# A change to a kernel

A Trainium2 kernel in raw Bass. Each change is traced through the code before it is run; then its result is given, and at the end why.

## The inputs

From the reference program:

~~~python
kernel_name = 'mk_gnn_resnorm_d1_gnn_r32_cc2a6d'
~~~

The reference program's inputs, by name, type and shape:

~~~text
x: float32 [3125, 32]
src: int32 [100000]
dst: int32 [100000]
edge_attr_3: float32 [100000, 3]
L0_gnn_stn1_w: float32 [125, 1, 64]
L0_gnn_stn1_b: float32 [64]
L0_gnn_stn2_w: float32 [125, 64, 64]
L0_gnn_stn2_b: float32 [64]
L0_gnn_stn3_w: float32 [64, 64]
L0_gnn_stn3_b: float32 [64]
L0_gnn_stn4_w: float32 [64, 3]
L0_gnn_stn4_b: float32 [3]
L0_gnn_conv_w: float32 [125, 32, 32]
L0_gnn_conv_b: float32 [32]
~~~

## The kernel

This version passes the check below. Parts that the changes do not touch are left out, as marked.

~~~python
import concourse.bass as bass
from concourse import mybir
from contextlib import ExitStack
F32 = mybir.dt.float32
BF16 = mybir.dt.bfloat16
F16 = mybir.dt.float16
I32 = mybir.dt.int32
ALU = mybir.AluOpType
ACT = mybir.ActivationFunctionType
AX = mybir.AxisListType
P = 128
N, FIN, FH = 3125, 32, 64
E, D = 100000, 3
KS = 5
K = KS ** D
NT = -(-N // P)
EP, ET = P, 784
# ... lines 18 to 22 left out
TPB = 32
BASE = NT * TPB
PAIRS = NT // 2
MQ = 8
NM = P // MQ
OT = P // NM
ROUNDS = -(-(EP * ET // MQ) // P)
LATER = ROUNDS - PAIRS
ST = BASE + ROUNDS * OT
assert E <= EP * ET and (EP * ET - E) // SPREAD < Q and ROUNDS % 2 == 0 and PAIRS < ROUNDS
W = 7
A0, COL, ROW, CLO, CHI = 0, 3, 4, 5, 6
HX = FH + FIN
BIG = 3.0e38
class Chain:
    def __init__(self, eng, sem):
        self.eng, self.sem, self.base, self.n = eng, sem, 0, 0
    def did(self, ins):
        ins.then_inc(self.sem, 1)
        self.n += 1
        return self.sem, self.base + self.n
    def need(self, ticket):
        self.eng.wait_ge(*ticket)
    def turn(self, start, it, per):
        self.base, self.n = start + it * per, 0
    def close(self, start, turns, per):
        assert self.n == per, (self.n, per)
        self.base, self.n = start + turns * per, 0
    def now(self):
        return self.base + self.n
def hold(eng, sem, value, held):
    eng.wait_ge(sem, value)
    eng.sem_inc(held, 1)
def spline_net(nc, x, src, dst, attr, w1, b1, w2, b2, w3, b3, w4, b4, wc, bc, out):
    with ExitStack() as ctx:
        def sb(name, shape, dt=F32, c=ctx):
            return c.enter_context(nc.sbuf_tensor(name, shape, dt))
        def ps(name, shape, dt=F32, c=ctx):
            return c.enter_context(nc.psum_tensor(name, shape, dt))
        def sem(name):
            return ctx.enter_context(nc.semaphore(name))
        slots = nc.dram_tensor("slots", (P * ST, W), F32, kind="Internal").ap()
        held = {e: sem(f"held_{e}") for e in ("pe", "act", "dve", "pool", "sp")}
# ... lines 66 to 74 left out
        rec = sb("rec", [P, ST, W])
        blocks = sb("blocks", [P, NT, FH])
        hid = sb("hid", [P, NT, FH])
# ... lines 78 to 80 left out
        ov_lo, ov_hi, ovn_i = sb("ov_lo", [P, ROUNDS]), sb("ov_hi", [P, ROUNDS]), sb("ovn_i", [P, ROUNDS], I32)
# ... lines 82 to 86 left out
        t_nodes = nc.dram_tensor("t_nodes", (NT * P, D), F32, kind="Internal").ap()
# ... lines 88 to 91 left out
        to_table(nc, sem, hid, table)
        with ExitStack() as c2:
            extra = sb("extra", [P, NT, FH], F32, c2)
            conv(nc, sb, ps, sem, held, rec, of_block, of_half, iota, ident, rounds, blocks, extra, hid, ov_lo, ov_hi, w2, table, x_slots)
            with ExitStack() as c3:
# ... lines 97 to 101 left out
                last_conv(nc, sb, ps, sem, held, rec, ovn_i, t_sb, t_nodes, t_row, of_tile, ident, iota, npid, one, rounds,
                          blocks, extra, hid, inv_degree, bt2, wt3, bt3, wt4, bt4, ov_lo, ov_hi, wc, x_slots, x, x_nodes, apart, apart_o)
                finish(nc, sb, sem, (*node_sems, 2), blocks, extra[:, :, 0:FIN], inv_degree, btc, x_nodes, out)
def place_edges(nc, ab, sb, ps, sem, held, src, dst, attr, slots, iota, pid, npid, one, ident, deg, rounds):
    G = 14
    C = 7
    SC = 28
# ... lines 109 to 152 left out
    masked = sb("masked", [EP, C, 3, NT], F32, ab)
# ... lines 154 to 159 left out
    beyond, far = sb("beyond", [EP, SC], F32, ab), sb("far", [EP, SC], F32, ab)
# ... lines 161 to 165 left out
    with ExitStack() as pa:
# ... lines 167 to 186 left out
        def _(sp):
            sp.wait_ge(padded, 2)
            for to, of in split(src, src_i, 1):
                sp.dma_start(to, of).then_inc(src_in, 16)
            sp.wait_ge(padded, 4)
            for to, of in split(dst, dst_i, 1):
                sp.dma_start(to, of).then_inc(dst_in, 16)
            for to, of in split(attr.rearrange("e d -> (e d)"), edge_attr, D):
                sp.dma_start(to, of).then_inc(attr_in, 16)
# ... lines 196 to 198 left out
            with sp.Fori(0, CHUNKS) as it:
                for u in range(2):
                    hold(sp, sent[u], (it + 1) * (16 * SC), held["sp"])
                    sp.sem_inc(rec_free, 1)
        @block.gpsimd
        def _(pool):
# ... lines 205 to 207 left out
            pool.iota(tail[:, 0:whole * SPREAD], [[0, whole], [1, SPREAD]], base=N, channel_multiplier=0).then_inc(padded, 1)
            pool.iota(tail[:, whole * SPREAD:], [[1, ET - REST - whole * SPREAD]], base=N, channel_multiplier=0).then_inc(padded, 1)
            nc.gpsimd.memset(dst_i[:, REST:ET], 0).then_inc(padded, 1)
            nc.gpsimd.memset(edge_attr[:, REST * D:ET * D], 0.0).then_inc(padded, 1)
# ... lines 212 to 216 left out
            ch.did(nc.gpsimd.affine_select(out=ident[:, :], in_=ident[:, :], compare_op=ALU.not_equal, fill=1.0,
                                           base=0, pattern=[[-1, P]], channel_multiplier=1))
            ch.did(nc.gpsimd.affine_select(out=lower[:, :], in_=ones[:, :], compare_op=ALU.is_gt, fill=0.0,
                                           base=0, pattern=[[-1, P]], channel_multiplier=1))
            t = ch.did(nc.gpsimd.affine_select(out=upper[:, :], in_=ones[:, :], compare_op=ALU.is_gt, fill=0.0,
                                               base=0, pattern=[[1, P]], channel_multiplier=-1))
# ... lines 223 to 232 left out
        def _(dve):
            ch = Chain(dve, dve_a)
            dve.sem_inc(bc_free, 2)
            dve.sem_inc(lookup_free, 1)
            dve.sem_inc(rec_free, 2)
# ... lines 238 to 431 left out
        def _(pe):
            pe.sem_inc(hist_ready, 2)
            pe.sem_inc(bc_ready, 2)
            pe.sem_inc(found_ready, 2)
# ... lines 436 to 453 left out
            def fetch(c, u):
                hold(pe, hot_t_ready, c + 1, held["pe"])
                hold(pe, lookup_free, c + 1, held["pe"])
                for j in range(C):
                    b, jj = (0, j) if j < SPLIT else (1, j - SPLIT)
                    last = nc.tensor.matmul(lookup[:EP, b, jj * TB:(jj + 1) * TB], hot_t[:, u, j, 0:EP],
                                            places[:, u, j].rearrange("p w h -> p (w h)"), start=True, stop=True)
                last.then_inc(found_ready, 1)
# ... lines 462 to 479 left out
        def _(act):
            ch = Chain(act, act_b)
            act.sem_inc(hist_free, 1)
            def take_counts(n, k, g):
                hold(act, hist_ready, n + 3, held["act"])
                to = run[:, bass.ds(k, 1)].rearrange("p k h t -> p (k h) t")[:, :, g * G + 1:(g + 1) * G + 1]
                nc.scalar.copy(to.rearrange("p h t -> p t h"), hist[:, 0:G * NT].rearrange("p (t h) -> p t h", h=NT)).then_inc(hist_free, 1)
# ... lines 487 to 525 left out
def each_round(eng, used, first, count, inner, body, per=1):
    with eng.Fori(0, count // inner) as a, eng.If(a * (inner * per) + first * per < used):
        with eng.Fori(0, inner) as b, eng.If(a * (inner * per) + b * per + first * per < used):
            body(a * inner + b + first)
def ramps(ch, parts, knee, up):
    v, ts = ch.eng, slice(parts[0][0].start, parts[-1][0].stop)
    for to, at, _ in parts:
# ... lines 533 to 540 left out
    for to, _, taken in parts:
# ... lines 542 to 549 left out
def first_layer(nc, sb, ps, sem, held, g, node_sems):
    rec, slots, blocks, over, rounds, hid = g["rec"], g["slots"], g["blocks"], g["over"], g["rounds"], g["hid"]
    of_block, of_mini, of_half, of_tile = g["of_block"], g["of_mini"], g["of_half"], g["of_tile"]
    iota, pid, ident = g["iota"], g["pid"], g["ident"]
    F = FH
# ... lines 555 to 561 left out
    with ExitStack() as c:
# ... lines 563 to 594 left out
        dve_o, s_spread, s_added, s_spread_last, s_added_all, s_dve = [sem(n + "one") for n in (
            "dve_o_", "spread_ready_", "added_", "spread_last_", "added_all_", "dve_g_")]
        node_done, tail = node_stage(nc, sb, node_sems, c, blocks, g["inv_degree"], g["bt1"], F, hid, "one")
# ... lines 598 to 603 left out
        def _(sp):
            s = slots.rearrange("(p t) c -> p t c", p=P)
            sp.dma_start(rec[:, BASE:BASE + OB * OT, :], s[:, BASE:BASE + OB * OT, :]).then_inc(rec_o_in, 16)
# ... lines 607 to 609 left out
            with sp.Fori(0, PAIRS) as it:
                e = bass.ds(it * (2 * TPB), 2 * TPB)
                sp.dma_start(rec[:, e, :], s[:, e, :]).then_inc(rec_in, 16)
                hold(sp, rec_in, (it + 1) * 16, held["sp"])
            sp.dma_start(rec[:, PAIRS * 2 * TPB:BASE, :], s[:, PAIRS * 2 * TPB:BASE, :]).then_inc(rec_in, 16)
            hold(sp, rec_in, (PAIRS + 1) * 16, held["sp"])
            def load(o):
                e = bass.ds(o * RT + BASE, RT)
                sp.dma_start(rec[:, e, :], s[:, e, :]).then_inc(rec_in, 16)
# ... lines 619 to 624 left out
            for to, of, n in (("bt1", "b1", FH), ("btc", "bc", FIN), ("bt4", "b4", D)):
                sp.dma_start(g[to][:, :], g[of].unsqueeze(0).to_broadcast([P, n])).then_inc(small_in, 16)
# ... lines 627 to 631 left out
        def _(dve):
# ... lines 633 to 635 left out
            dve.sem_inc(block_ready, 1)
# ... lines 637 to 661 left out
            dve.sem_inc(block_ready, 1)
            dve.sem_inc(hat_ready, 1)
            def make(ch, c0, at, tiles):
# ... lines 665 to 679 left out
                dve.sem_inc(hat_ready, 1)
# ... lines 681 to 695 left out
                t = ch.did(nc.vector.tensor_copy(g["ovn_i"][:, n], ovn[:, n]))
                ch.need(t)
                t = ch.did(nc.vector.tensor_scalar(ov_i[:, n], g["ovn_i"][:, n], P - 1, None, ALU.bitwise_and))
# ... lines 699 to 701 left out
                t = ch.did(nc.vector.tensor_scalar(ov_i[:, n], g["ovn_i"][:, n], 7, None, ALU.arith_shift_right))
# ... lines 703 to 711 left out
            def later():
# ... lines 713 to 720 left out
                dve.sem_inc(const_done, 1)
# ... lines 722 to 732 left out
            def pair(it, first):
# ... lines 734 to 752 left out
            och = Chain(nc.vector, dve_o)
# ... lines 754 to 774 left out
        def _(pool):
            nc.gpsimd.memset(sums_o[:, :, :, :], 0.0).then_inc(rec_clear, 1)
            nc.gpsimd.memset(sums[:, :, :, :], 0.0).then_inc(rec_clear, 1)
            pool.sem_inc(hat2_ready, 1)
# ... lines 779 to 798 left out
        def _(pe):
            pe.sem_inc(sum_ready, 2)
            pe.wait_ge(w_in, 16 * CG)
            pe.wait_ge(rec_clear, 2)
            def add(c, v, tiles, many):
                hold(pe, hats_ready, c + 1, held["pe"])
                hold(pe, hat2_ready, c + 2, held["pe"])
                hold(pe, sums_copied, c + 1, held["pe"])
                n = many * KS
                for j in range(tiles):
                    jj, q = divmod(j, CG)
                    last = nc.tensor.matmul(sum_ps[q * Q:q * Q + KK, v, jj * n:(jj + 1) * n], hat01[:, v, j, :],
                                            hat2[:, v, j * n:(j + 1) * n], start=True, stop=True)
                last.then_inc(sum_ready, 1)
# ... lines 813 to 833 left out
            def name_pieces(at, many):
                nc.tensor.matmul(mini_ps[:, 0:many * OT], first_of[:, :], rec[:, at, ROW], start=True, stop=True).then_inc(mini_ready, 1)
# ... lines 836 to 849 left out
            def pair(it, first):
# ... lines 851 to 877 left out
        def _(act):
            act.sem_inc(sums_copied, 2)
            act.sem_inc(turned_copied, 1)
# ... lines 881 to 923 left out
def node_stage(nc, sb, node_sems, c, blocks, inv_degree, bias, F, hid, name, x_nodes=None):
# ... lines 925 to 970 left out
def to_table(nc, sem, hid, table):
    stored = sem("table_stored")
    with nc.Block() as block:
        @block.sync
        def _(sp):
            sp.dma_start(table.rearrange("(t p) f -> p t f", p=P)[:, :, 0:FH], hid[:, :, :]).then_inc(stored, 16)
            sp.wait_ge(stored, 16)
def finish(nc, sb, sem, node_sems, blocks, extra, inv_degree, bias, x_nodes, out):
    with ExitStack() as c:
        s_dve, s_out = sem("dve_f_three"), sem("out_stored")
# ... lines 981 to 996 left out
def conv(nc, sb, ps, sem, held, rec, of_block, of_half, iota, ident, rounds, blocks, extra, hid, ov_lo, ov_hi, weights, table, x_slots):
    name, F = "two", FH
    UT = 1024 // (NQ * F)
    NU = TPB // UT
    PARTS = 4
# ... lines 1002 to 1004 left out
    FIRST = [("u", 0), ("u", 1), ("r", 0), ("r", 1), ("u", 2), ("u", 3), ("r", 2), ("r", 3), ("u", 4), ("u", 5),
             ("r", 4), ("r", 5), ("r", 6), ("r", 7), ("u", 6), ("u", 7)]
    POS = {k: n for n, k in enumerate(FIRST)}
    LEN = len(FIRST)
    S = LEN + NU
    assert len(FIRST) == NU + OT
    with ExitStack() as c:
# ... lines 1012 to 1039 left out
        basis_ready, apart_ready, agg_done, agg_copied, rows_ready, rows_copied, turned, blocks_copied, weights_in, s_dve = [sem(n + name) for n in (
# ... lines 1041 to 1045 left out
        came = [[sem(f"came{u}_{h}_{name}") for h in range(PARTS)] for u in range(2)]
        o_came = [sem(f"o_came{h}_{name}") for h in range(OT // 2)]
        index, index_o = sb("index", [P, 2, TPB], I32, c), sb("index_o", [P, OT], I32, c)
# ... lines 1049 to 1051 left out
        class Half:
# ... lines 1053 to 1062 left out
            def mini(self, j):
                return self.users + POS["r", j]
        LONE = Half(None, 0)
        class Late:
# ... lines 1067 to 1069 left out
            def mini(self, j):
# ... lines 1071 to 1073 left out
        def _(dve):
            ch, och = Chain(nc.vector, s_dve), Chain(nc.vector, o_dve)
            dve.sem_inc(apart_ready, NU)
# ... lines 1077 to 1079 left out
            used = used_rounds(dve, rounds)
            ch.need(ch.did(nc.vector.tensor_copy(half_ps, of_half[:, :])))
            nc.vector.memset(extra[:, :, :], 0.0)
            near, far = slice(0, TPB), slice(TPB, TPB + OT)
# ... lines 1084 to 1111 left out
            def prepare(h):
                ch.need((s_dve, ch.now()))
                if h is not LONE:
                    dve.wait_ge(basis_ready, h.turn * NU)
                    if not h.second:
                        dve.wait_ge(o_unit_ready, h.round * OT)
                parts = [from_rec(near, bass.ds(h.block * TPB, TPB))]
                if not h.second:
                    parts.append(from_rec(far, bass.ds(h.o * OT + BASE, OT)))
                ch.need(ramps_out(ch, parts))
                ch.need(pairs_out(ch, slice(0, TPB if h.second else TPB + OT)))
            def unit(h, i):
                if i >= 2:
                    dve.wait_ge(agg_done, h.user(i - 2) + 1)
                elif h is not LONE:
                    dve.wait_ge(agg_done, h.users - 1 + i)
                cross(basis[:, i % 2], slice(i * UT, (i + 1) * UT), UT).then_inc(basis_ready, 1)
                if i % UP == 0:
                    dve.wait_ge(came[h.feat][i // UP], h.seen * (16 * TPB // PARTS))
                nc.vector.tensor_tensor(apart[:, i % 2], feat[:, h.feat, i * UT:(i + 1) * UT, 0:F].unsqueeze(2).to_broadcast([P, UT, NQ, F]),
                                        block_ps.unsqueeze(1).unsqueeze(3).to_broadcast([P, UT, NQ, F]), ALU.mult).then_inc(apart_ready, 1)
            def mini(r, j):
                if j % 2 == 0:
                    dve.wait_ge(o_came[j // 2], (r.round + 1) * 32)
                if j >= 2:
                    dve.wait_ge(agg_done, r.mini(j - 2) + 1)
# ... lines 1138 to 1152 left out
            def first(h):
# ... lines 1154 to 1187 left out
        def _(act):
            act.dma_start(wt[:, :], weights.rearrange("k i o -> k (i o)")).then_inc(weights_in, 16)
            act.sem_inc(agg_copied, 2)
            act.sem_inc(x_ready, 1)
            act.sem_inc(o_x_ready, 1)
            act.sem_inc(blocks_copied, 1)
            used = used_rounds(act, rounds)
            def take_x(h, part):
# ... lines 1196 to 1198 left out
                act.wait_ge(came[h.feat][part], h.seen * (16 * TPB // PARTS))
# ... lines 1200 to 1202 left out
            def take(h, i):
                act.wait_ge(agg_done, h.user(i) + 1)
                nc.scalar.copy(agg[:, :, h.second, :].rearrange("p f (q t) -> p f q t", q=NQ)[:, :, :, i * UT:(i + 1) * UT],
                               agg_ps[:K, (i if h.second else POS["u", i]) % 2, :].rearrange("p (t q f) -> p f q t", t=UT, q=NQ)).then_inc(agg_copied, 1)
            def take_mini(r, j):
                act.wait_ge(agg_done, r.mini(j) + 1)
# ... lines 1209 to 1226 left out
            def first(h):
# ... lines 1228 to 1257 left out
        def _(pe):
            pe.sem_inc(o_added, 2)
            pe.wait_ge(weights_in, 16)
            used = used_rounds(pe, rounds)
            def unit(h, i):
                at = (i if h.second else POS["u", i]) % 2
                hold(pe, basis_ready, h.turn * NU + i + 1, held["pe"])
                hold(pe, apart_ready, h.turn * NU + (NU + i + 1), held["pe"])
                hold(pe, agg_copied, h.user(i) + 1, held["pe"])
                for j in range(UT):
                    last = nc.tensor.matmul(agg_ps[:K, at, j * NQ * F:(j + 1) * NQ * F], basis[:, i % 2, j, :],
                                            apart[:, i % 2, j].rearrange("p q f -> p (q f)"), start=True, stop=True)
                last.then_inc(agg_done, 1)
            def mini(r, j):
# ... lines 1272 to 1305 left out
            def add(r):
                hold(pe, o_spread, r.round + 1, held["pe"])
                for n, (b0, b1) in enumerate(banks):
                    hold(pe, o_added, r.round * NB + n + 1, held["pe"])
                    nc.tensor.matmul(add_ps[:, n % 2, 0:(b1 - b0) * F], hot_o[:, :],
                                     spread[:, b0:b1, :].rearrange("p t f -> p (t f)"), start=True, stop=True).then_inc(o_add_done, 1)
            def first(h):
# ... lines 1313 to 1342 left out
        def _(pool):
            used = used_rounds(pool, rounds)
            def take(h):
                if h is not LONE:
                    hold(pool, apart_ready, h.turn * NU, held["pool"])
                    hold(pool, x_ready, h.turn, held["pool"])
                nc.gpsimd.tensor_copy(index[:, h.feat, :], rec[:, bass.ds(h.block * TPB, TPB), COL]).then_inc(index_ready, 1)
                hold(pool, index_ready, h.turn + 1, held["pool"])
            def part(h, p):
                for j in range(p * TPB // PARTS, (p + 1) * TPB // PARTS):
                    pool.indirect_dma_start(feat[:, h.feat, j, :], None, table,
                                            bass.IndirectOffsetOnAxis(ap=index[:, h.feat, j:j + 1], axis=0)).then_inc(came[h.feat][p], 16)
            def take_minis(r):
# ... lines 1356 to 1358 left out
                nc.gpsimd.tensor_copy(index_o[:, :], rec[:, bass.ds(r.o * OT + BASE, OT), COL]).then_inc(o_index_ready, 1)
                hold(pool, o_index_ready, r.round + 1, held["pool"])
            def minis(p):
                for j in range(2 * p, 2 * p + 2):
                    pool.indirect_dma_start(feat_o[:, j, :], None, table,
                                            bass.IndirectOffsetOnAxis(ap=index_o[:, j:j + 1], axis=0)).then_inc(o_came[p], 16)
            def first(h):
# ... lines 1366 to 1388 left out
        def _(sp):
            sp.sem_inc(x_free, 1)
            sp.sem_inc(o_x_free, 1)
            used = used_rounds(sp, rounds)
            def store(h):
# ... lines 1394 to 1397 left out
                sp.sem_inc(x_free, 1)
            def store_minis(r):
# ... lines 1400 to 1403 left out
                sp.sem_inc(o_x_free, 1)
# ... lines 1405 to 1412 left out
            each_round(sp, used, PAIRS + 1, LATER - 1, LATER - 1, lambda o: store_minis(Late(o)))
def last_conv(nc, sb, ps, sem, held, rec, ovn_i, t_sb, t_nodes, t_row, of_tile, ident, iota, npid, one, rounds,
              blocks, extra, hid, inv_degree, bt2, wt3, bt3, wt4, bt4, ov_lo, ov_hi, weights, x_slots, x, x_nodes, apart, apart_o):
    F = FIN
    UT = 1024 // (NQ * F)
    NU = TPB // UT
    R = 4
    U = 2 * NU
    G, G_TILES = U - 2, UT
    PAIR = 2 * TPB
    GATHERED = PAIR - G * G_TILES
    BATCH = PAIR + OT
    NH = NM // 2
    OU = OT // 2
    CG = P // F
    ORDER = [("u", 0), ("u", 1), ("r", 0), ("u", 2), ("r", 1), ("u", 3), ("r", 2), ("u", 4), ("r", 3), ("u", 5), ("u", 6), ("u", 7)]
    LONE = [("u", 0), ("u", 1), ("r", 0), ("u", 2), ("r", 1), ("u", 3), ("r", 2), ("r", 3)]
    S = len(ORDER)
    POS = {k: n for n, k in enumerate(ORDER)}
    POS_LONE = {k: n for n, k in enumerate(LONE)}
    TAIL = PAIRS * S + len(LONE)
# ... lines 1434 to 1436 left out
    with ExitStack() as c:
        up = sb("up3", [P, BATCH, D, KS], F32, c)
# ... lines 1439 to 1446 left out
        ident_b = sb("ident_b", [P, P], BF16, c)
        ident_g = sb("ident_g", [P, F], F32, c)
        low = sb("low", [P, PAIR], BF16, c)
        hi_mask = sb("hi_mask3", [P, 2, G_TILES, NT], F32, c)
        away = sb("away3", [P, 2, G_TILES, P], BF16, c)
# ... lines 1452 to 1463 stand in the diff
        agg_ps = ps("agg_ps3", [P, 2, 1024], F32, c)
        banks = [(b, min(b + 512 // F, NT)) for b in range(0, NT, 512 // F)]
        bank = agg_ps[:, :, :].rearrange("p u (h n) -> p (u h) n", h=2)
        flat = agg[0:FH].rearrange("p f u n -> p (f u n)")
        wide = NT * P
        y_t, e_t = flat[:, 0:wide], flat[:, wide:2 * wide]
        e3_t = basis[0:FH].rearrange("p r t k -> p (r t k)")[:, 0:wide]
        bt4_knots = sb("bt4_knots", [P, D], F32, c)
# ... lines 1472 to 1474 left out
        row_o_ps = out_ps[:, 480:480 + OT * D]
        lo_bc = ps("lo_bc3", [P, G_TILES, P], BF16, c)
        got = ps("got", [P, G_TILES, P], F32, c)
        add_ps = got[:, :, :].rearrange("p t n -> p (t n)")[:, 0:NT * F]
        basis_ready, agg_done, agg_copied, rows_ready, rows_copied, turned, blocks_copied, weights_in = [sem(n + "_3") for n in (
            "basis_ready", "agg_done", "agg_copied", "rows_ready", "rows_copied", "turned", "blocks_copied", "weights_in")]
        apart_in = [sem("apart_in0_3"), sem("apart_in1_3")]
        low_ready, bc_ready, away_ready, hot_ready, got_ready, masked_ready, s_const, s_dve = [sem(n + "_3") for n in (
            "low_ready", "bc_ready", "away_ready", "hot_ready", "got_ready", "masked_ready", "const", "dve")]
        parts_ready, consts_ready, t_row_in = sem("parts_ready"), sem("consts_ready"), sem("t_row_in")
# ... lines 1485 to 1498 stand in the diff
            if isinstance(it, int) and it == PAIRS:
                return PAIRS * S + POS_LONE[kind, i]
            return it * S + POS[kind, i]
        def tail_user(o, i):
            return o * OU + (TAIL - (PAIRS + 1) * OU + i)
        def group(it, i):
            return it * G + (U + i)
        def before(it, i):
            return (it + 1) * S + POS["u", i - R] + 1 if i >= R else it * S + POS["u", i + R] + 1
        block = c.enter_context(nc.Block())
        @block.sync
        def _(sp):
# ... lines 1511 to 1515 left out
            for i, (a, b) in enumerate(GR):
                sp.wait_ge(m_t, i + 1)
                sp.dma_start(t_nodes[a * P:b * P, :].rearrange("(t p) d -> p t d", p=P), t_sb[:, a:b, :]).then_inc(m_stored, 16)
            sp.wait_ge(m_stored, 16 * NG)
            for q in range(NQ):
                sp.dma_start(t_row[q * Q:(q + 1) * Q, 0:BASE, :].rearrange("p (b j) d -> p b (j d)", j=Q),
                             t_nodes.rearrange("(b q j) d -> q b (j d)", q=NQ, j=Q)[q:q + 1].to_broadcast([Q, NT, Q * D])).then_inc(t_row_in, 16)
            sp.wait_ge(x_clear, 5)
            for p in range(2):
                sp.sem_inc(apart_in[p], 1)
            used = used_rounds(sp, rounds)
            def unit(it, i):
                turn = it * (U // 2) + i // 2
                hold(sp, agg_done, before(it, i), held["sp"])
                hold(sp, apart_in[i % 2], turn * 64 + 1, held["sp"])
                for q in range(NQ):
                    k = slice(q * Q, (q + 1) * Q)
                    sp.dma_start(apart[k, i % R, :, q, :],
                                 x_slots[k, bass.ds(it * (PAIR * F) + i * (UT * F), UT * F)].rearrange("p (t f) -> p t f", f=F)).then_inc(apart_in[i % 2], 16)
            def over_round(o, free):
                hold(sp, agg_done, free, held["sp"])
                for g in range(NM):
                    k = slice(g * MQ, (g + 1) * MQ)
                    sp.dma_start(apart_o[k, :, g % NH, :],
                                 x_slots[k, bass.ds(o * (OT * F) + BASE * F, OT * F)].rearrange("p (t f) -> p t f", f=F)).then_inc(o_feat_in, 16)
            over_round(0, S)
            with sp.Fori(0, PAIRS) as it:
                for i in range(U):
                    unit(it, i)
                over_round(it + 1, S + user(it, "r", OU - 1) + 1)
            for i in range(NU):
                unit(PAIRS, i)
            each_round(sp, used, PAIRS + 1, LATER - 1, LATER - 1, lambda o: over_round(o, tail_user(o, 0) + S))
        @block.gpsimd
        def _(pool):
            used = used_rounds(pool, rounds)
            nc.gpsimd.memset(x_nodes[:, :, :], 0.0).then_inc(x_clear, 1)
            nc.gpsimd.memset(t_row[:, BASE:BASE + PAIR, :], 0.0).then_inc(x_clear, 1)
# ... lines 1554 to 1580 stand in the diff
            def total(i):
                a, b = GR[i]
                nch.did(nc.vector.tensor_tensor(hid[:, a:b, :], blocks[:, a:b, 0:FH], extra[:, a:b, :], ALU.add))
            def mean(i):
                a, b = GR[i]
                dve.wait_ge(m_node, i + 1 if i < 2 else 2 * i)
                nch.did(nc.vector.tensor_tensor(hid[:, a:b, :], hid[:, a:b, :], inv_degree[:, a:b].unsqueeze(2).to_broadcast([P, b - a, FH]), ALU.mult))
            def low_part(i, of, to, ready, done):
                ts = slice(GR[i][0] * P, GR[i][1] * P)
                dve.wait_ge(ready, i + 1)
                nc.vector.tensor_scalar(to[:, ts], of[:, ts], 0.0, None, ALU.min).then_inc(done, 1)
            def elu(i, of, e, ready, done):
                ts = slice(GR[i][0] * P, GR[i][1] * P)
                dve.wait_ge(ready, i + 1)
                nc.vector.scalar_tensor_tensor(out=of[:, ts], in0=e[:, ts], scalar=-1.0, in1=of[:, ts], op0=ALU.add, op1=ALU.max).then_inc(done, 1)
            def shift(i):
                a, b = GR[i]
                dve.wait_ge(m_w4, i + 1)
                nc.vector.scalar_tensor_tensor(out=t_sb[:, a:b, :], in0=got[:, i % 2 * 4, 0:(b - a) * D].rearrange("p (t d) -> p t d", d=D),
                                               scalar=float(KS - 1), in1=bt4_knots[:, :].unsqueeze(1).to_broadcast([P, b - a, D]),
                                               op0=ALU.mult, op1=ALU.add).then_inc(m_t, 1)
            def expand_const():
                cch.did(nc.vector.tensor_copy(lanes_i[:, :], iota[:, :]))
                t = cch.did(nc.vector.tensor_scalar(lane_i[:, :], npid[:, :], -1.0, None, ALU.mult))
                cch.need(t)
                cch.did(nc.vector.tensor_scalar(lanes_i[:, :], lanes_i[:, :], 3, None, ALU.arith_shift_right))
                t = cch.did(nc.vector.tensor_scalar(lane_i[:, :], lane_i[:, :], NM - 1, None, ALU.bitwise_and))
                cch.need(t)
                cch.did(nc.vector.tensor_copy(lanes[:, :], lanes_i[:, :]))
                t = cch.did(nc.vector.tensor_copy(lane[:, :], lane_i[:, :]))
                cch.need(t)
                cch.did(nc.vector.tensor_scalar(expand_o[:, :], lanes[:, :], lane[:, :], None, ALU.is_equal))
# ... lines 1613 to 1653 left out
            t = pch.did(nc.vector.tensor_tensor(t_rest[:, 0, :], t_flat, t_part[:, 0, :], ALU.subtract))
            pch.need(t)
            t = pch.did(nc.vector.tensor_copy(t_part[:, 1, :], t_rest[:, 0, :]))
            pch.need(t)
            t = pch.did(nc.vector.tensor_tensor(t_rest[:, 1, :], t_rest[:, 0, :], t_part[:, 1, :], ALU.subtract))
            pch.need(t)
            pch.did(nc.vector.tensor_copy(t_part[:, 2, :], t_rest[:, 1, :]))
            def mask_group(pair, i, g, to):
                u = i % 2
                t = ch.did(nc.vector.tensor_tensor(hi_mask[:, u], iota[:, 0:NT].unsqueeze(1).to_broadcast([P, G_TILES, NT]),
                                                   rec[:, group_tiles(pair, i), CHI].unsqueeze(2).to_broadcast([P, G_TILES, NT]),
# ... lines 1665 to 1667 left out
                nc.vector.tensor_tensor(masked[:, u], got[:, :, 0:NT * D].rearrange("p c (h d) -> p c h d", d=D),
                                        hi_mask[:, u].unsqueeze(3).to_broadcast([P, G_TILES, NT, D]), ALU.mult).then_inc(masked_ready, 1)
                dve.wait_ge(masked_ready, g + 2)
                return ch.did(nc.vector.tensor_reduce(to, masked[:, u].rearrange("p c h d -> p c d h"), AX.X, ALU.add))
            def step(ch, to, e, came):
                return ch.did(nc.vector.tensor_tensor(to, rec[:, e, A0:A0 + D], came, ALU.add))
            def hats_of(ch, ts, tiles, parts):
                at = ts.start * D * (KS - 1)
                knee = hat01[:, :, :].rearrange("p t k -> p (t k)")[:, at:at + tiles * D * (KS - 1)].rearrange("p (t d k) -> p t d k", d=D, k=KS - 1)
                for j in range(KS - 1):
                    t = ch.did(nc.vector.tensor_scalar(knee[:, :, :, j], moved[:, ts, :], float(j), float(j + 1), ALU.max, ALU.min))
# ... lines 1679 to 1684 left out
                for to, e, n in parts:
                    t = ch.did(nc.vector.scalar_tensor_tensor(out=up[:, to, 0, :], in0=rec[:, e, ROW].unsqueeze(2).to_broadcast([P, n, KS]), scalar=1.0,
                                                              in1=up[:, to, 0, :], op0=ALU.min, op1=ALU.mult))
                ch.need(t)
                return ch.did(nc.vector.tensor_tensor(hat01[:, ts, :].rearrange("p t (a b) -> p t a b", a=KS),
                                                      up[:, ts, 0, :].unsqueeze(3).to_broadcast([P, tiles, KS, KS]),
# ... lines 1691 to 1704 stand in the diff
                ch.need(t)
                t = hats_of(ch, slice(0, BATCH), BATCH, ((slice(0, PAIR), e, PAIR), (mini, eo, OT)))
                ch.need(t)
            def cross(to, ts, tiles):
                return nc.vector.tensor_tensor(to.rearrange("p t (a b) -> p t a b", b=KS),
                                               hat01[:, ts, :].unsqueeze(3).to_broadcast([P, tiles, KS * KS, KS]),
                                               up[:, ts, 2, :].unsqueeze(2).to_broadcast([P, tiles, KS * KS, KS]),
                                               ALU.mult)
            def base(it, i):
                dve.wait_ge(agg_done, before(it, i))
                cross(basis[:, i % R], slice(i * UT, (i + 1) * UT), UT).then_inc(basis_ready, 1)
# ... lines 1716 to 1724 stand in the diff
                t = ch.did(nc.vector.tensor_tensor(hi_o[:, :], iota[:, 0:NT], ov_hi[:, bass.ds(o, 1)].to_broadcast([P, NT]), ALU.is_equal))
                ch.need(t)
                dve.wait_ge(o_turned_copied, o + 1)
                nc.vector.tensor_tensor(spread, turned_ot[:, :].unsqueeze(1).to_broadcast([P, NT, F]),
                                        hi_o[:, :].unsqueeze(2).to_broadcast([P, NT, F]), ALU.mult).then_inc(o_spread, 1)
            def sum_up(n):
                dve.wait_ge(o_add_done, n)
# ... lines 1732 to 1751 stand in the diff
                    t = mask_group(it + 1, i, group(it, i), t_col[:, i * G_TILES:(i + 1) * G_TILES, :])
# ... lines 1753 to 1772 stand in the diff
            dve.wait_ge(o_added, PAIRS + 1)
            spread_out(ch, PAIRS)
            sum_up(PAIRS + 2)
            ostart, oper = och.n, 12
            def over_round(o):
# ... lines 1778 to 1786 stand in the diff
                t = och.did(nc.vector.tensor_tensor(moved[:, mini, :], moved[:, mini, :], t_row_o[:, :, :], ALU.subtract))
                och.need(t)
                t = hats_of(och, mini, OT, ((mini, eo, OT),))
                och.need(t)
                base_o(tail_user(o, 0) + S)
                dve.wait_ge(o_basis_ready, o + 1)
                spread_out(och, o)
                sum_up(o + 2)
                hold(dve, o_added, o + 2, held["dve"])
            each_round(dve, used, PAIRS + 1, LATER - 1, LATER - 1, over_round)
        @block.scalar
        def _(act):
            act.dma_start(wt[:, :], weights.rearrange("k i o -> k (i o)")).then_inc(weights_in, 16)
            act.sem_inc(agg_copied, 2)
            act.sem_inc(away_ready, 1)
            act.sem_inc(blocks_copied, 1)
            def take_low(pair, tiles):
                nc.scalar.copy(low[:, 0:tiles], rec[:, bass.ds(pair * PAIR, tiles), CLO]).then_inc(low_ready, 1)
# ... lines 1805 to 1811 left out
            def take(n, it, i, at):
                act.wait_ge(agg_done, n + S + 1)
                u, ts = i // NU, slice(i % NU * UT, (i % NU + 1) * UT)
                nc.scalar.copy(agg[:, :, u, :].rearrange("p f (q t) -> p f q t", q=NQ)[:, :, :, ts],
                               agg_ps[:K, at % 2, :].rearrange("p (t q f) -> p f q t", t=UT, q=NQ)).then_inc(agg_copied, 1)
            def take_o(n, i, at):
                act.wait_ge(agg_done, n + S + 1)
# ... lines 1819 to 1823 left out
            def take_user(it, kind, i):
                at = (POS_LONE if isinstance(it, int) else POS)[kind, i]
                if kind == "u":
                    take(user(it, kind, i), it, i, at)
# ... lines 1828 to 1841 left out
            def with_bias(i, of, bias, to, ready, done):
                a, b = GR[i]
                hold(act, ready, i + 1, held["act"])
                nc.scalar.activation(to[:, a * P:b * P], of[0:FH, 0:(b - a) * P], ACT.Identity, bias=bias[:, :]).then_inc(done, 1)
# ... lines 1846 to 1864 left out
            used = used_rounds(act, rounds)
# ... lines 1866 to 1902 left out
        def _(pe):
            pe.sem_inc(agg_done, S)
            pe.sem_inc(bc_ready, 2)
            pe.sem_inc(got_ready, 2)
# ... lines 1907 to 1913 left out
            def fetch(g, i):
                hold(pe, hot_ready, g + 1, held["pe"])
                hold(pe, masked_ready, g + 1, held["pe"])
                for j in range(G_TILES):
                    for part in range(3):
                        last = nc.tensor.matmul(got[:, j, 0:NT * D], hot[:, i % 2, j, :], t_part[:, part, :],
                                                start=(part == 0), stop=(part == 2))
                last.then_inc(got_ready, 1)
            def unit(it, i):
                at = (POS_LONE if isinstance(it, int) else POS)["u", i]
                hold(pe, basis_ready, it * U + i + 1, held["pe"])
                hold(pe, apart_in[i % 2], it * (U // 2 * 64) + i // 2 * 64 + 65, held["pe"])
                hold(pe, agg_copied, user(it, "u", i) + 1, held["pe"])
                for j in range(UT):
                    last = nc.tensor.matmul(agg_ps[:K, at % 2, j * NQ * F:(j + 1) * NQ * F], basis[:, i % R, j, :],
                                            apart[:, i % R, j].rearrange("p q f -> p (q f)"), start=True, stop=True)
                last.then_inc(agg_done, 1)
# ... lines 1931 to 1964 left out
            def add(n, g):
                hold(pe, o_spread, n, held["pe"])
                hold(pe, masked_ready, g, held["pe"])
                for b0, b1 in banks:
                    last = nc.tensor.matmul(add_ps[:, b0 * F:b1 * F], hot_o[:, :], spread[:, b0:b1, :], start=True, stop=True)
                last.then_inc(o_add_done, 1)
            def turn_node(i):
# ... lines 1972 to 1975 left out
                for n in range(a, b):
                    last = nc.tensor.transpose(bank[0:FH, i % 2, (n - a) * P:(n - a + 1) * P], hid[:, n, :], ident[:, :])
# ... lines 1978 to 1984 left out
            def fourth(i):
# ... lines 1986 to 1989 left out
                for n in range(a, b):
                    last = nc.tensor.matmul(got[:, i % 2 * 4, (n - a) * D:(n - a + 1) * D], e_t[:, n * P:(n + 1) * P], wt4[:, :], start=True, stop=True)
# ... lines 1992 to 2001 left out
            for g in range(U):
# ... lines 2003 to 2006 left out
                fetch(g, g)
            pe.wait_ge(consts_ready, CONSTS)
            row_o(0)
            pe.wait_ge(weights_in, 16)
            used = used_rounds(pe, rounds)
            with pe.Fori(0, PAIRS) as it:
                unit(it, 0)
# ... lines 2014 to 2035 stand in the diff
                hold(pe, o_turned_copied, it + 1, held["pe"])
                hold(pe, agg_copied, user(it, "u", U - 1) + 3, held["pe"])
                weigh(rows_ps, 2 * P, lambda f: agg[:, f, :, :].rearrange("p u n -> p (u n)")).then_inc(rows_ready, 1)
                turn_low(group(it, G), 0, it + 3)
                hold(pe, rows_copied, it + 1, held["pe"])
# ... lines 2041 to 2043 left out
            for kind, i in LONE:
                run(PAIRS, kind, i)
                if (kind, i) == ("u", 1):
                    add(PAIRS + 1, group(PAIRS, 0) + 1)
            hold(pe, blocks_copied, PAIRS + 1, held["pe"])
            weigh_o(PAIRS, user(PAIRS, "r", OU - 1))
# ... lines 2050 to 2056 left out
            add(PAIRS + 2, group(PAIRS, 0) + 1)
            hold(pe, blocks_copied, PAIRS + 2, held["pe"])
            def over_round(o):
                row_o(o)
                for i in range(OU):
                    unit_o(o, tail_user(o, i), i, i)
                weigh_o(o, tail_user(o, OU - 1))
                turn_o(o)
                hold(pe, o_added, o + 1, held["pe"])
                add(o + 2, group(PAIRS, 0) + 1)
                hold(pe, o_turned_copied, o + 1, held["pe"])
            each_round(pe, used, PAIRS + 1, LATER - 1, LATER - 1, over_round)
# ... lines 2069 to 2084 left out
~~~

## The check

Each version is built for the chip and then run in the instruction-level simulator with its race detector on. The run must end, and the outputs must be finite and agree with the reference within bounds. A version can fail by a data race, a semaphore race, a deadlock, NaN or inf, wrong values, a read of memory that it has not written, or a refusal by the build. The simulator fills memory that was never written with NaN and refuses most reads of bytes that still belong to an earlier tile.

## Change 1, to the kernel above

~~~diff
--- before.py
+++ after.py
@@ -1452,12 +1452,13 @@
         hot = sb("hot3", [P, 2, G_TILES, P], BF16, c)
         masked = sb("masked3", [P, 2, G_TILES, NT, D], F32, c)
         t_col = sb("t_col", [P, G * G_TILES, D], F32, c)
-        t_far = sb("t_far", [P, GATHERED + OT, D], F32, c)
+        t_far = sb("t_far", [P, GATHERED, D], F32, c)
         moved = sb("moved", [P, BATCH, D], F32, c)
         t_part = sb("t_part", [P, 3, NT * D], BF16, c)
-        t_rest = sb("t_rest", [P, 2, NT * D], F32, c)
+        t_rest = masked[:, :, :, :, :].rearrange("p u c h d -> p (u c h d)")[:, 0:2 * NT * D].rearrange("p (u h) -> p u h", u=2)
         expand_o = sb("expand_o", [P, P], F32, c)
-        lanes_i, lanes, lane_i, lane = sb("lanes_i", [P, P], I32, c), sb("lanes", [P, P], F32, c), sb("lane_i", [P, 1], I32, c), sb("lane", [P, 1], F32, c)
+        lanes_i, lane_i, lane = sb("lanes_i", [P, P], I32, c), sb("lane_i", [P, 1], I32, c), sb("lane", [P, 1], F32, c)
+        lanes = masked[:, 1].rearrange("p c h d -> p (c h d)")[:, 0:P]
         t_mini, t_minis, t_row_o = sb("t_mini", [P, D], F32, c), sb("t_minis", [P, OT, D], F32, c), sb("t_row_o", [P, OT, D], F32, c)
         hot_o, hi_o = sb("hot_o3", [P, P], F32, c), sb("hi_o3", [P, NT], F32, c)
         spread = hid[:, :, 0:F]
@@ -1485,14 +1486,21 @@
         m_node, m_turned, m_y, m_low, m_exp, m_hid, m_w3, m_y3, m_low3, m_exp3, m_act3, m_w4, m_t, m_stored = [sem("m_" + n) for n in (
             "node", "turned", "y", "low", "exp", "hid", "w3", "y3", "low3", "exp3", "act3", "w4", "t", "stored")]
         x_clear, x_back = sem("x_clear"), sem("x_back")
-        t_index = sb("t_index", [P, GATHERED + OT], I32, c)
+        t_index = sb("t_index", [P, PAIRS + 1, GATHERED + OT], I32, c)
+        t_late_i = sb("t_late_i", [P, OT], I32, c)
         t_mini_i = sb("t_mini_i", [P, 1], I32, c)
-        t_index_ready, t_came, t_taken = [sem(n) for n in ("t_index_ready", "t_came", "t_taken")]
+        t_index_ready, t_came, t_came_o, t_taken = [sem(n) for n in ("t_index_ready", "t_came", "t_came_o", "t_taken")]
         o_basis_ready, o_rows_ready, o_rows_copied, o_turned, o_turned_copied, o_dve, o_spread, o_add_done, o_added = [
             sem("o_" + n + "3") for n in ("basis_ready_", "rows_ready_", "rows_copied_", "turned_", "turned_copied_", "dve_",
                                           "spread_", "add_done_", "added_")]
         o_mini_came, o_mini_ready, o_row_ready, o_row_copied, o_feat_in = [sem(n) for n in (
             "o_mini_came", "o_mini_ready", "o_row_ready", "o_row_copied", "o_feat_in")]
+        def far_of(o):
+            return extra[:, bass.ds(o * 2 - 2, 2), F:F + GATHERED * D // 2].rearrange("p h (t d) -> p h t d", d=D)
+        def minis_of(o):
+            return hid[:, bass.ds(o, 1), F:F + OT * D].rearrange("p o (t d) -> p (o t) d", d=D)
+        def mini_of(o):
+            return hid[:, bass.ds(o, 1), F + OT * D:F + (OT + 1) * D]
         def group_tiles(pair, i):
             return bass.ds(pair * PAIR + i * G_TILES, G_TILES)
         def user(it, kind, i):
@@ -1554,27 +1562,41 @@
             nc.gpsimd.memset(hot_o[:, :], 0.0).then_inc(x_clear, 1)
             nc.gpsimd.memset(apart[:, :, :, :, :], 0.0).then_inc(x_clear, 1)
             nc.gpsimd.memset(apart_o[:, :, :, :], 0.0).then_inc(x_clear, 1)
+            cols = rec[:, 0:(PAIRS + 1) * PAIR, COL].rearrange("p (o t) -> p o t", t=PAIR)
+            cols_o = rec[:, BASE:BASE + (PAIRS + 1) * OT, COL].rearrange("p (o t) -> p o t", t=OT)
+            nc.gpsimd.tensor_copy(t_index[:, :, 0:GATHERED], cols[:, :, G * G_TILES:PAIR]).then_inc(t_index_ready, 1)
+            nc.gpsimd.tensor_copy(t_index[:, :, GATHERED:], cols_o).then_inc(t_index_ready, 1)
+            pool.wait_ge(t_index_ready, 2)
             pool.wait_ge(m_stored, 16 * NG)
-            def take(o, pair):
-                hold(pool, t_taken, o + 1, held["pool"])
+            def gather(to, index, came):
+                pool.indirect_dma_start(to, None, t_nodes, bass.IndirectOffsetOnAxis(ap=index, axis=0)).then_inc(came, 16)
+            for o in range(PAIRS + 1):
+                if o:
+                    hold(pool, o_mini_came, o * 16, held["pool"])
+                    hold(pool, t_came_o, o * (16 * OT), held["pool"])
+                gather(hid[:, o, F + OT * D:F + (OT + 1) * D], ovn_i[:, o:o + 1], o_mini_came)
+                for j in range(OT):
+                    gather(hid[:, o, F + j * D:F + (j + 1) * D], t_index[:, o, GATHERED + j:GATHERED + j + 1], t_came_o)
+                if o > 1:
+                    hold(pool, t_came, (o - 1) * (16 * GATHERED), held["pool"])
+                if o:
+                    for j in range(GATHERED):
+                        h, i = divmod(j, GATHERED // 2)
+                        gather(extra[:, o * 2 - 2 + h, F + i * D:F + (i + 1) * D], t_index[:, o, j:j + 1], t_came)
+            def late(o):
+                hold(pool, t_taken, o - PAIRS, held["pool"])
+                hold(pool, o_mini_came, o * 16, held["pool"])
+                hold(pool, t_came_o, o * (16 * OT), held["pool"])
                 nc.gpsimd.tensor_copy(t_mini_i[:, :], ovn_i[:, bass.ds(o, 1)])
-                if pair:
-                    nc.gpsimd.tensor_copy(t_index[:, 0:GATHERED], rec[:, bass.ds(o * PAIR + G * G_TILES, GATHERED), COL])
-                nc.gpsimd.tensor_copy(t_index[:, GATHERED:], rec[:, bass.ds(o * OT + BASE, OT), COL]).then_inc(t_index_ready, 1)
-                hold(pool, t_index_ready, o + 1, held["pool"])
-                pool.indirect_dma_start(t_mini[:, :], None, t_nodes,
-                                        bass.IndirectOffsetOnAxis(ap=t_mini_i[:, 0:1], axis=0)).then_inc(o_mini_came, 16)
-                for j in range(0 if pair else GATHERED, GATHERED + OT):
-                    pool.indirect_dma_start(t_far[:, j, :], None, t_nodes,
-                                            bass.IndirectOffsetOnAxis(ap=t_index[:, j:j + 1], axis=0)).then_inc(t_came, 16)
-            take(0, False)
-            with pool.Fori(0, PAIRS) as it:
-                take(it + 1, True)
-            each_round(pool, used, PAIRS + 1, LATER - 1, LATER - 1, lambda o: take(o, False))
+                nc.gpsimd.tensor_copy(t_late_i[:, :], rec[:, bass.ds(o * OT + BASE, OT), COL]).then_inc(t_index_ready, 1)
+                hold(pool, t_index_ready, o - (PAIRS - 2), held["pool"])
+                gather(t_mini[:, :], t_mini_i[:, 0:1], o_mini_came)
+                for j in range(OT):
+                    gather(t_far[:, j, :], t_late_i[:, j:j + 1], t_came_o)
+            each_round(pool, used, PAIRS + 1, LATER - 1, LATER - 1, late)
         @block.vector
         def _(dve):
             dve.sem_inc(masked_ready, 1)
-            dve.sem_inc(t_taken, 1)
             nc.vector.tensor_copy(ident_b[:, :], ident[:, :]).then_inc(s_const, 1)
             nch, cch, pch = Chain(nc.vector, m_node), Chain(nc.vector, consts_ready), Chain(nc.vector, parts_ready)
             ch, och = Chain(nc.vector, s_dve), Chain(nc.vector, o_dve)
@@ -1691,14 +1713,21 @@
                                                       up[:, ts, 1, :].unsqueeze(2).to_broadcast([P, tiles, KS, KS]),
                                                       ALU.mult))
             near, far, mini = slice(0, G * G_TILES), slice(G * G_TILES, PAIR), slice(PAIR, BATCH)
-            def prepare(it):
+            def prepare(it, first=False):
                 e, eo = bass.ds(it * PAIR, PAIR), bass.ds(it * OT + BASE, OT)
                 step(ch, moved[:, near, :], bass.ds(it * PAIR, G * G_TILES), t_col[:, :, :])
-                dve.wait_ge(t_came, it * (16 * (GATHERED + OT)) + 16 * OT)
-                step(ch, moved[:, far, :], bass.ds(it * PAIR + G * G_TILES, GATHERED), t_far[:, 0:GATHERED, :])
-                t = step(ch, moved[:, mini, :], eo, t_far[:, GATHERED:, :])
-                ch.need(t)
-                dve.sem_inc(t_taken, 1)
+                if first:
+                    step(ch, moved[:, far, :], bass.ds(it * PAIR + G * G_TILES, GATHERED), t_far[:, :, :])
+                else:
+                    dve.wait_ge(t_came, it * (16 * GATHERED))
+                    ch.did(nc.vector.tensor_tensor(moved[:, far, :].rearrange("p (h t) d -> p h t d", h=2),
+                                                   rec[:, bass.ds(it * PAIR + G * G_TILES, GATHERED), A0:A0 + D].rearrange("p (h t) d -> p h t d", h=2),
+                                                   far_of(it), ALU.add))
+                dve.wait_ge(t_came_o, it * (16 * OT) + 16 * OT)
+                t = step(ch, moved[:, mini, :], eo, minis_of(it))
+                ch.need(t)
+                if first:
+                    dve.sem_inc(t_taken, 1)
                 ch.did(nc.vector.tensor_tensor(moved[:, 0:PAIR, :], moved[:, 0:PAIR, :], t_row[:, e, :], ALU.subtract))
                 dve.wait_ge(o_row_copied, it + 1)
                 t = ch.did(nc.vector.tensor_tensor(moved[:, mini, :], moved[:, mini, :], t_row_o[:, :, :], ALU.subtract))
@@ -1716,9 +1745,9 @@
             def base_o(free):
                 dve.wait_ge(agg_done, free)
                 cross(basis_o[:, :, :], mini, OT).then_inc(o_basis_ready, 1)
-            def row_nodes(o):
+            def row_nodes(o, of):
                 dve.wait_ge(o_mini_came, (o + 1) * 16)
-                nc.vector.tensor_tensor(t_minis[:, :, :], t_mini[:, :].unsqueeze(1).to_broadcast([P, OT, D]),
+                nc.vector.tensor_tensor(t_minis[:, :, :], of.to_broadcast([P, OT, D]),
                                         of_tile[:, :].unsqueeze(2).to_broadcast([P, OT, D]), ALU.mult).then_inc(o_mini_ready, 1)
             def spread_out(ch, o):
                 nc.vector.tensor_tensor(hot_o[:, :], iota[:, :], ov_lo[:, bass.ds(o, 1)].to_broadcast([P, P]), ALU.is_equal)
@@ -1732,20 +1761,22 @@
                 nc.vector.tensor_tensor(extra[:, :, 0:F], extra[:, :, 0:F], add_ps.rearrange("p (t f) -> p t f", f=F), ALU.add).then_inc(o_added, 1)
             for i in range(U):
                 if i == 5:
-                    row_nodes(0)
+                    row_nodes(0, mini_of(0))
                 t = mask_group(0, i, i, t_col[:, i * G_TILES:(i + 1) * G_TILES, :] if i < G else t_far[:, (i - G) * G_TILES:(i - G + 1) * G_TILES, :])
             ch.need(t)
             dve.wait_ge(t_row_in, 16 * NQ)
             dve.wait_ge(x_clear, 5)
-            prepare(0)
+            prepare(0, True)
+            def open_pair(it):
+                ch.need((s_dve, ch.now()))
+                base(it, 0)
+                base(it, 1)
+                base_o(it * S + POS["r", OU - 1] + 1)
+            open_pair(0)
             start, per = ch.n, 2 * G + 16
             used = used_rounds(dve, rounds)
             with dve.Fori(0, PAIRS) as it:
                 ch.turn(start, it, per)
-                ch.need((s_dve, ch.now()))
-                base(it, 0)
-                base(it, 1)
-                base_o(it * S + POS["r", OU - 1] + 1)
                 base(it, 2)
                 base(it, 3)
                 for i in range(G):
@@ -1753,20 +1784,17 @@
                     if i == 0:
                         sum_up(it + 1)
                     if i == 1:
-                        row_nodes(it + 1)
+                        row_nodes(it + 1, mini_of(it + 1))
                     if 1 <= i < 1 + U - R:
                         base(it, i - 1 + R)
                 ch.need(t)
                 dve.wait_ge(basis_ready, it * U + U)
                 dve.wait_ge(o_basis_ready, it + 1)
                 prepare(it + 1)
+                open_pair(it + 1)
                 dve.wait_ge(o_added, it + 1)
                 spread_out(ch, it)
             ch.close(start, PAIRS, per)
-            ch.need((s_dve, ch.now()))
-            base(PAIRS, 0)
-            base(PAIRS, 1)
-            base_o(PAIRS * S + POS["r", OU - 1] + 1)
             base(PAIRS, 2)
             base(PAIRS, 3)
             sum_up(PAIRS + 1)
@@ -1778,9 +1806,9 @@
                 och.turn(ostart, o - (PAIRS + 1), oper)
                 eo = bass.ds(o * OT + BASE, OT)
                 dve.wait_ge(o_added, o + 1)
-                row_nodes(o)
-                dve.wait_ge(t_came, o * (16 * OT) + 16 * OT + PAIRS * 16 * GATHERED)
-                t = step(och, moved[:, mini, :], eo, t_far[:, GATHERED:, :])
+                row_nodes(o, t_mini[:, :].unsqueeze(1))
+                dve.wait_ge(t_came_o, o * (16 * OT) + 16 * OT)
+                t = step(och, moved[:, mini, :], eo, t_far[:, 0:OT, :])
                 och.need(t)
                 dve.sem_inc(t_taken, 1)
                 dve.wait_ge(o_row_copied, o + 1)
@@ -2014,22 +2042,24 @@
                 turn_low(group(it, 1), 1, it + 2)
                 fetch(group(it, 0), 0)
                 unit(it, 1)
-                add(it + 1, group(it, 0) + 2)
                 for i in range(OU):
                     run(it, "r", i)
+                    if i == 0:
+                        add(it + 1, group(it, 0) + 2)
                     if i + 2 < G:
                         turn_low(group(it, i + 2), i + 2, it + 2)
                     if i == 0:
+                        unit(it, 2)
                         hold(pe, o_added, it + 1, held["pe"])
                     fetch(group(it, i + 1), i + 1)
                     if i == 2:
                         hold(pe, blocks_copied, it + 1, held["pe"])
                         row_o(it + 1)
-                    if i + 2 < OU + 1:
+                    if 0 < i < OU - 1:
                         unit(it, i + 2)
                 unit(it, 5)
+                fetch(group(it, 5), 5)
                 weigh_o(it + 1, user(it, "r", OU - 1))
-                fetch(group(it, 5), 5)
                 unit(it, 6)
                 turn_o(it)
                 unit(it, 7)
~~~

### Trace

1. The diff in order.
- `t_far` shrinks to `GATHERED` tiles. `t_rest` and `lanes` become views of `masked`.
- `t_index` grows to `[P, PAIRS + 1, 24]`. `t_late_i` and semaphore `t_came_o` are new.
- `far_of`, `minis_of` and `mini_of` name columns F and up of `extra` and `hid`.
- Pool: indices are built once, 13 rounds are gathered by a Python loop, and `late(o)` serves the rest. The initial `t_taken` increment goes.
- DVE: `prepare` reads the new places, `row_nodes` takes its source, and `open_pair(it+1)` moves ahead of `spread_out(ch, it)`.
- PE: `add` moves behind r0, `unit(it, 2)` ahead of the `o_added` hold, `fetch(.., 5)` ahead of `weigh_o`.

2. Constants: NT=25, BASE=800, PAIRS=12, OT=8, ROUNDS=98, F=32, UT=8, U=8, R=4, G=6, GATHERED=16, OU=4, S=12. NQ=4 follows from Q=32, consistent with `(b q j)` over 128.

3. Space per partition. Added: `t_index` 1248-96=1152 B, `t_late_i` 32 B, total 1184. Freed: `t_far` 96, `t_rest` 600, `lanes` 512, total 1208. The net is 24 B less, so no growth.

4. Do the views of `masked` collide? `masked` has 1200 words. `t_rest` takes words 0..149 and `lanes` words 600..727, so they are disjoint. `lanes` is written by `tensor_copy(lanes, lanes_i)` and read by the `expand_o` op after `cch.need(t)`. `t_rest` is last read by the copy into `t_part[:, 2, :]`. The first overwrite is the multiply of `mask_group(0, 0, ..)`, later on the same FIFO engine and fed by `got`, a product of `t_part`. Dtypes are F32 as before. The call of `expand_const` is left out; nothing printed places it later.

5. Are the new places inside their rows? `minis_of`: columns 32..55; `mini_of`: 56..58; rows o=0..12 of 25. `far_of(o)`: rows 2o-2..2o-1, so 0..23, columns 32..55. `spread` and the sums use columns 0..31 only. No byte is shared.

6. Who touches those columns earlier? `total` reads all of `extra`, and `hid` is transposed by `turn_node`. Both feed `t_sb`, whose stores raise `m_stored`; Pool waits for `16 * NG` before the first gather. `finish` takes `extra[:, :, 0:FIN]`. The clearing of `extra` for the sums is in lines left out, so its width and place cannot be checked.

7. Index sources. `cols` covers rec tiles 0..831, sliced 48..63 of each 64; for o=12 that is 816..831, the tiles the old `take(12, True)` read. `cols_o` covers 800..903, 13 rounds of 8. The shapes are [P,13,16] and [P,13,8], matching. Both copies raise `t_index_ready`, and `wait_ge(.., 2)` precedes every gather. `ovn_i[:, o:o+1]` is I32 and was filled in the first layer.

8. Semaphore counts. `t_came_o`: a round adds 128, and round o is issued after ≥128o, so DVE's wait 128(it+1) needs all of round it. `t_came`: 256 per round, issue of round 2 after ≥256, round 12 after 2816; DVE waits 256·it, giving 256 at it=1 and 3072 at it=12. `o_mini_came`: 16 each, held likewise. The Trainium skill's page on DMA bandwidth warns that two DMAs in flight on one semaphore can satisfy an earlier count; these holds keep rounds apart, so a partial round cannot be mistaken for a whole one.

9. `late(13)`: `t_taken`≥1 comes from `prepare(0, True)` after `ch.need(t)`, hence after both `t_far` reads. `o_mini_came`≥208=13·16 and `t_came_o`≥1664=13·128 are met by the loop. `t_index_ready`≥3 is 2 plus this copy. `late(14)` needs `t_taken`≥2, given by DVE's round 13. The index tiles are overwritten only after their previous gathers landed. DVE then waits 14·128 for round 13, matching.

10. Operand forms. `far_of(it)` gives [P,2,8,3], equal to the split `moved` and `rec`; `cross` already uses three free dims on DVE. `minis_of` merges a size-1 dim with t, which is expressible as step 3, count 8. `mini_of` is [P,1,3] before broadcast, like `t_mini.unsqueeze(1)`.

11. Does `open_pair(it+1)` overwrite live data? `base(it+1,0)` waits for (it+1)·12+8; `agg_done` starts at 12 and u4 of pair it makes 12+12it+8, the same number, so basis slot 0 is free. `base(it+1,1)` asks +10, u5. `base_o` asks +9, r3. `hat01` and `up` are rewritten by `prepare(it+1)` only after `basis_ready`≥8it+8 and `o_basis_ready`≥it+1; bases of pair it+1 come afterwards, so both counts still mean pair it. At it=0 the waits 8, 10 and 9 are below 12.

12. Chain counts: the non-first `prepare` still has three additions, and `open_pair` ticks nothing on `ch`; `per` = 28 stays.

13. PE order of `agg_done`: u0, u1, r0, u2, r1, u3, r2, u4, r3, u5, u6, u7, equal to ORDER. The bound `0 < i < 3` gives units 3 and 4, with 2 placed by hand.

14. Can the new orders lock? DVE masks group 0, then `sum_up(it+1)` waits for `add`; PE reaches it after r0, whose `basis_o` was made in `open_pair`. `unit(it, 2)` needs `base(it,2)`, issued before the masks. `fetch(.., 5)` needs group 4 masked; DVE's base 6 and base 7 before it or after it wait for u2 and u3, already issued. `open_pair` waits for u5, ahead of fetch 5 on PE. `spread_out(it)` waits for `turn_o(it)`, which waits on nothing printed from DVE. `add` still asks masked_ready g+2 before it writes `got`, and fetch 1 still follows `hold(pe, o_added, ..)`. ACT's loop is left out, so whether it takes the rows of `weigh_o` before serving group 5 cannot be seen.

15. Weighed: every printed count closes. The riskiest new access is the free-running gathers into `hid` and `extra`; `pool.wait_ge(m_stored, 16 * NG)` and the disjoint columns close it. What remains is ACT's hidden order and the hidden clear of `extra`. The forecast is a pass.

Verdict before the run: it passes the check (chance of passing: 80 in 100).

### Result

The version passed the check.

## Why change 1 passed

A near version was refused by the build:

~~~text
AssertionError: ran out of SBUF while allocating tensor t_index (dt.int32[128, 13, 24]); need 1248B, have 1108B (base=228236, top=229344)
  line 2109, in kernel: spline_net(nc, *args)
  line 102, in spline_net: last_conv(nc, sb, ps, sem, held, rec, ovn_i, t_sb, t_nodes, t_row, of_tile, ident, iota, npid, one, rounds,
  line 1488, in last_conv: t_index = sb("t_index", [P, PAIRS + 1, GATHERED + OT], I32, c)
  line 59, in sb: return c.enter_context(nc.sbuf_tensor(name, shape, dt))
~~~

From that version to this one:

~~~diff
--- before.py
+++ after.py
@@ -1458,5 +1458,6 @@
         t_rest = masked[:, :, :, :, :].rearrange("p u c h d -> p (u c h d)")[:, 0:2 * NT * D].rearrange("p (u h) -> p u h", u=2)
         expand_o = sb("expand_o", [P, P], F32, c)
-        lanes_i, lanes, lane_i, lane = sb("lanes_i", [P, P], I32, c), sb("lanes", [P, P], F32, c), sb("lane_i", [P, 1], I32, c), sb("lane", [P, 1], F32, c)
+        lanes_i, lane_i, lane = sb("lanes_i", [P, P], I32, c), sb("lane_i", [P, 1], I32, c), sb("lane", [P, 1], F32, c)
+        lanes = masked[:, 1].rearrange("p c h d -> p (c h d)")[:, 0:P]
         t_mini, t_minis, t_row_o = sb("t_mini", [P, D], F32, c), sb("t_minis", [P, OT, D], F32, c), sb("t_row_o", [P, OT, D], F32, c)
         hot_o, hi_o = sb("hot_o3", [P, P], F32, c), sb("hi_o3", [P, NT], F32, c)
@@ -1585,4 +1586,6 @@
             def late(o):
                 hold(pool, t_taken, o - PAIRS, held["pool"])
+                hold(pool, o_mini_came, o * 16, held["pool"])
+                hold(pool, t_came_o, o * (16 * OT), held["pool"])
                 nc.gpsimd.tensor_copy(t_mini_i[:, :], ovn_i[:, bass.ds(o, 1)])
                 nc.gpsimd.tensor_copy(t_late_i[:, :], rec[:, bass.ds(o * OT + BASE, OT), COL]).then_inc(t_index_ready, 1)
~~~

The tightest place is SBUF. `t_index` grows to `[P, PAIRS + 1, GATHERED + OT]`, which is 13 · 24 · 4 = 1248 B per partition. The near version kept `lanes` as its own `[P, P]` F32 tensor of 512 B, and the message reports "need 1248B, have 1108B", 140 B short. Here `lanes = masked[:, 1].rearrange(...)[:, 0:P]` allocates nothing, so 1620 B are free at that point and about 350 B remain after `t_index`. `t_late_i` (32 B) and `t_mini_i` (4 B) fit in them. The rule is the builder's space limit, taken from the message.

The view starts at word 600 of `masked`, beyond the 150 words of `t_rest`. Its ordering against `mask_group` rests on left-out calls, and the checker's pass supports it.

The other difference is in `late`: `hold(pool, o_mini_came, o * 16, ...)` and `hold(pool, t_came_o, o * (16 * OT), ...)`. `t_taken` reaches 1 after `prepare(0, True)`, so without these holds round 13 could be issued while round 12's gathers still count on the same semaphores. The Trainium skill's page on DMA bandwidth says that two DMAs in flight on one semaphore can meet a wait early. The near build stopped before this could show: not run.

The trace in hindsight. Step 3 decided the space question. Its sums recount correctly: 1184 B added, 1208 B freed, of which 512 B are `lanes`, which the near version did not free; it fell 140 B short. Steps 8 and 9 closed the shared semaphores, with holds at 208 and 1664 before round 13. Step 11 closed the early `open_pair`, whose waits of +8, +10 and +9 recount. One detail of step 9 is false: it speaks of "both `t_far` reads", but `prepare(0, True)` reads `t_far` once, in the `far` step, since the `mini` step now reads `minis_of(0)`. Its conclusion holds, because `ch.need(t)` comes after that read. Steps 4, 6 and 14 rested partly on left-out lines: the call of `expand_const`, the clear of `extra`, and the bodies of the ACT loop and `turn_o`. The pass settles those doubts for the checker only; nothing here was run on a chip."}

To carry over. When a change enlarges an SBUF tensor in a nearly full kernel, add up every allocation gained and dropped in bytes, and check that each buffer turned into a view is dead before its host is written. When a later phase reuses a DMA semaphore, check that its issuer holds for the earlier phase's full count before issuing, or is ordered behind an engine that has.
